# A change to a kernel

A Trainium2 kernel in raw Bass. Each change is traced through the code before it is run; then its result is given, and at the end why.

## The inputs

The reference program's inputs, by name, type and shape:

~~~text
L0_attn_x: float32 [16, 512, 128]
L0_attn_Wq: float32 [128, 128]
L0_attn_Wk: float32 [128, 128]
L0_attn_Wv: float32 [128, 128]
L0_attn_Wo: float32 [128, 128]
L0_attn_W_down_kv: float32 [128, 32]
L0_attn_W_up_k: float32 [32, 128]
L0_attn_W_up_v: float32 [32, 128]
L0_ffn_wq: float32 [128, 128]
L0_ffn_wk: float32 [128, 128]
L0_ffn_wv: float32 [128, 128]
L0_ffn_wo: float32 [128, 128]
L0_ffn_w_router: float32 [128, 8]
L0_ffn_wg: float32 [8, 128, 384]
L0_ffn_wu: float32 [8, 128, 384]
L0_ffn_wd: float32 [8, 384, 128]
L0_ffn_g1: float32 [128]
L0_ffn_g2: float32 [128]
~~~

## The kernel

This version passes the check below. Parts that the changes do not touch are left out, as marked.

~~~python
from contextlib import ExitStack
import numpy as np
import concourse.bass as bass
# ... lines 4 to 9 stand in the diff
P = 128
BATCH, SEQ, D = 16, 512, 128
HEADS, HD = 16, 8
QT = SEQ // P
LATENT = 32
# ... lines 15 to 24 stand in the diff
TERMS = 6
# ... lines 26 to 29 left out
Q_UP, K_DOWN, Q_DOWN, K_UP = range(4)
STACKS = {DECAYED: [Q_UP, Q_DOWN, K_DOWN, K_UP], CAUSAL: [Q_UP, K_DOWN]}
SPLIT_AT = {DECAYED: [(1, 2), (1, 5), (1, 8), (1, 11)], CAUSAL: [(1, 5), (2, 2)]}
NEAR_LOADS = 3
# ... lines 34 to 49 stand in the diff
    eng.wait_ge(sem, value)
def wait_apart(eng, passed, sem, value):
# ... lines 52 to 70 stand in the diff
    return (b, g - 2, par, ka) if ka else None
def flushed(b, g, par, ka, kp):
# ... lines 73 to 75 left out
def scored(b, g, par, ka, kp):
# ... lines 77 to 91 stand in the diff
        scaled = sb("scaled", [P, 4, SEQ])
        parts = sb("parts", [P, 4, 3, SEQ], BF16)
        values = [sb(f"values{i}", [P, QT, HEADS, HD + 1]) for i in range(2)]
        decay = sb("decay", [P, 2 * SEQ - P])
        grow = sb("grow", [P, SEQ])
        shrink = sb("shrink", [P, SEQ])
        causal = sb("causal", [P, SEQ])
        ident = sb("ident", [P, P])
# ... lines 100 to 103 left out
        x_in = sb("x_in", [P, QT, D])
        xn = sb("xn", [P, QT, D])
        xr = sb("xr", [P, QT, D])
        x_t = sb("x_t", [P, SEQ])
# ... lines 108 to 111 left out
        o_t = x_t
        junk = sb("junk", [P, 2, SEQ], BF16)
        bn = sb("bn", [P, QT, 6])
# ... lines 115 to 117 left out
        rstd = sb("rstd", [P, QT])
        rms = sb("rms", [P, QT])
        small = sb("small", [P, 4, QT])
# ... lines 121 to 128 left out
        wq = {DECAYED: sb("wq_a", [P, D]), CAUSAL: sb("wq_f", [P, D])}
        wk = {DECAYED: sb("wk_a", [P, D]), CAUSAL: sb("wk_f", [P, D])}
        wv = {DECAYED: sb("wv_a", [P, D]), CAUSAL: sb("wv_f", [P, D])}
# ... lines 132 to 137 stand in the diff
        score_b = [pb(f"score_b{i}", [P, 2 * SEQ]) for i in range(2)]
        heads_sum = pb("heads_sum", [P, SEQ])
        bank = pb("bank", [P, SEQ])
        bank_bf = bank[:, :].bitcast(BF16)
        sp_passed, dve_passed, pool_passed = sem("sp_passed"), sem("dve_passed"), sem("pool_passed")
        consts_loaded = sem("consts_loaded")
        wkv_loaded = sem("wkv_loaded")
        dve_setup = sem("dve_setup")
# ... lines 146 to 151 stand in the diff
        bn_done = sem("bn_done")
        moments_ready = sem("moments_ready")
        chain_done = sem("chain_done")
        xn_ready = sem("xn_ready")
        xr_ready = sem("xr_ready")
        xt_made, xt_taken = sem("xt_made"), sem("xt_taken")
        q_made, q_taken = sem("q_made"), sem("q_taken")
        k_made, k_taken = sem("k_made"), sem("k_taken")
        qrot_made, qrot_taken = sem("qrot_made"), sem("qrot_taken")
        krot_made, krot_taken = sem("krot_made"), sem("krot_taken")
        v_made, v_taken = sem("v_made"), sem("v_taken")
# ... lines 163 to 169 left out
        ln_stored = sem("ln_stored")
# ... lines 171 to 179 left out
        y_made, y_taken = sem("y_made"), sem("y_taken")
# ... lines 181 to 183 left out
        y_normed = sem("y_normed")
        residual_loaded = sem("residual_loaded")
        y_ready = sem("y_ready")
        y_stored = sem("y_stored")
        block = ctx.enter_context(nc.Block())
# ... lines 189 to 195 stand in the diff
        down = y[:, 0, 0:LATENT]
        wkv, wkv_t = y[:, 1, :], y[:, 2, :]
        down_t = y[0:LATENT, 3, :]
        @block.sync
        def _(sp):
# ... lines 201 to 246 left out
            def body(b, par, ka, kp, kn):
                p, q = b + 1, b - 1
# ... lines 249 to 260 stand in the diff
                    load_max_rows(scored(b, 0, par, ka, kp))
                if ka == DECAYED:
# ... lines 263 to 269 stand in the diff
                if ka == DECAYED:
                    load_far(b, 2, par)
                if kp:
                    if kn:
# ... lines 274 to 281 stand in the diff
                    for i in range(len(STACKS[kn])):
# ... lines 283 to 289 left out
                if ka:
                    load_max_rows(scored(b, 3, par, ka, kp))
                if kn == DECAYED:
# ... lines 293 to 302 stand in the diff
            pe.wait_ge(consts_loaded, 16 * len(CONSTS))
            pe.wait_ge(dve_setup, 3)
            nc.tensor.transpose(bank[:, 0:P], wkv, ident[:, :]).then_inc(fold_made, 1)
# ... lines 306 to 308 left out
            nc.tensor.matmul(bank[:, 0:P], down_t, up_k, start=True, stop=True).then_inc(fold_made, 1)
            pe.wait_ge(fold_taken, 3)
            nc.tensor.matmul(bank[:, 0:P], down_t, up_v, start=True, stop=True).then_inc(fold_made, 1)
# ... lines 312 to 317 stand in the diff
                wait(pe, a_maxed, n - 1)
# ... lines 319 to 366 left out
            def body(b, par, ka, kp, kn):
                p, q = b + 1, b - 1
                free = [(ot_taken, 4 * b - 3) if kp else (v_taken, b + 1) if ka else (fold_taken, 4)]
                def take_bank(taken, value):
                    wait(pe, *free[0])
                    free[0] = (taken, value)
                for g in range(GROUPS):
                    now, before = finishing(b, g, par, ka, kp), flushed(b, g, par, ka, kp)
                    maxed = scored(b, g, par, ka, kp)
                    for u in range(UNITS):
# ... lines 377 to 393 left out
                        if (g, u) == (0, 12) and kn:
                            take_bank(xt_taken, p + 1)
# ... lines 396 to 402 stand in the diff
                            last.then_inc(xt_made, 1)
                        if (g, u) == (0, 15) and kn:
                            take_bank(q_taken, p + 1)
                            pe.wait_ge(xt_taken, p + 1)
# ... lines 407 to 413 stand in the diff
                            take_bank(k_taken, p + 1)
# ... lines 415 to 421 stand in the diff
                            take_bank(v_taken, p + 1)
# ... lines 423 to 451 left out
        def _(act):
# ... lines 453 to 456 left out
            def body(b, par, ka, kp, kn):
                p, q = b + 1, b - 1
                for g in range(GROUPS):
                    now, before = finishing(b, g, par, ka, kp), flushed(b, g, par, ka, kp)
                    maxed = scored(b, g, par, ka, kp)
                    for u in range(UNITS):
# ... lines 463 to 476 left out
                        if u == 6 and before:
# ... lines 478 to 480 left out
                            nc.scalar.activation(heads_t[:, :], heads_sum[:, :], ACT.Copy).then_inc(pv_taken, 1)
                        if u == 5 and maxed:
                            mb, mg, _, kind = maxed
# ... lines 484 to 490 stand in the diff
                        if (g, u) == (0, 13) and kn:
                            act.wait_ge(xt_made, p + 1)
                            wait(act, v_made, p)
# ... lines 494 to 511 left out
                        if (g, u) == (2, 13) and kn:
                            act.wait_ge(v_made, p + 1)
                            wait(act, pv_done, 16 * b)
                            act.wait_ge(dve_setup, 8)
                            nc.scalar.activation(values[1 - par][:, :, :, 0:HD],
                                                 bank[:, :].rearrange("p (t h d) -> p t h d", t=QT, h=HEADS),
# ... lines 518 to 524 stand in the diff
        def _(dve):
            def link(n, ins):
                ins.then_inc(dve_setup, 1)
                dve.wait_ge(dve_setup, n)
# ... lines 529 to 532 left out
            link(3, nc.vector.tensor_tensor(wkv, wk_in, wv_in, ALU.add))
# ... lines 534 to 540 stand in the diff
                w3 = w[:, :].rearrange("p (h d) -> p h d", d=HD)
                nc.vector.tensor_scalar(rot[:, :, 0:half], w3[:, :, half:HD], -1.0, None, ALU.mult)
                last = nc.vector.tensor_copy(rot[:, :, half:HD], w3[:, :, 0:half])
            link(6, last)
# ... lines 545 to 557 stand in the diff
                            dve.wait_ge(k_made, p + 1)
# ... lines 559 to 562 left out
                            dve.wait_ge(scaled_ready, 4 * (p + 1))
# ... lines 564 to 570 stand in the diff
                              .then_inc(y_taken, 1)
# ... lines 572 to 595 left out
                        if (g, u) == (0, 7) and kn:
# ... lines 597 to 604 stand in the diff
                            last.then_inc(xn_ready, 1)
# ... lines 606 to 633 left out
                        if (g, u) == (1, 13) and kn == CAUSAL:
                            dve.wait_ge(k_made, p + 1)
# ... lines 636 to 642 stand in the diff
                            for i, (sg, su) in enumerate(SPLIT_AT[kn]):
                                if (g, u) == (sg, su + 1):
                                    dve.wait_ge(part0_ready, tensors_before(p, kn) + i + 1)
# ... lines 646 to 667 left out
        def _(pool):
# ... lines 669 to 705 left out
            def body(b, par, ka, kp, kn):
                p, q = b + 1, b - 1
                for g in range(GROUPS):
# ... lines 709 to 712 left out
                    for u in range(UNITS):
# ... lines 714 to 737 left out
                        if (g, u) == (0, 7) and kn == CAUSAL:
                            wait_apart(pool, pool_passed, chain_done, prep_chain(p, kn) + 6)
                            wait_apart(pool, pool_passed, xn_ready, p + 1)
                            wait_apart(pool, pool_passed, xt_made, p)
                            nc.gpsimd.tensor_tensor(xr[:, :, :], xn[:, :, :],
# ... lines 743 to 753 stand in the diff
                            for i, (sg, su) in enumerate(SPLIT_AT[kn]):
                                if (g, u) == (sg, su + 3):
                                    wait_apart(pool, pool_passed, part1_ready, tensors_before(p, kn) + i + 1)
# ... lines 757 to 771 left out
def experts_program(nc, t):
    ctx = ExitStack()
    with ctx:
        def sb(name, shape, dt=F32):
            return ctx.enter_context(nc.sbuf_tensor(name, shape, dt))
        def pb(name, shape, dt=F32):
            return ctx.enter_context(nc.psum_tensor(name, shape, dt))
        def sem(name):
            return ctx.enter_context(nc.semaphore(name))
        w_gate = sb("w_gate", [P, EXPERTS, HIDDEN])
        w_up = sb("w_up", [P, EXPERTS, HIDDEN])
        w_down = sb("w_down", [P, EXPERTS, HC, D])
# ... lines 784 to 786 left out
        lower = sb("lower", [P, EXPERTS, EXPERTS])
        half = sb("half", [P, QT])
# ... lines 789 to 791 left out
        x1 = [sb(f"x1_{i}", [P, QT, D]) for i in range(2)]
# ... lines 793 to 796 left out
        bn = sb("h_bn", [P, QT, 6])
        mom = sb("h_moments", [P, QT, 2])
# ... lines 799 to 804 left out
        top = sb("top", [P, QT])
# ... lines 806 to 810 left out
        total = sb("total", [P, QT])
        gate_ps = [pb(f"gate_ps{i}", [P, SEQ]) for i in range(2)]
        up_ps = [pb(f"up_ps{i}", [P, SEQ]) for i in range(2)]
        down_ps = [pb(f"down_ps{i}", [P, QT, D]) for i in range(2)]
# ... lines 815 to 821 stand in the diff
        rms_chain = sem("rms_chain")
# ... lines 823 to 838 left out
        block = ctx.enter_context(nc.Block())
# ... lines 840 to 842 left out
            return tensor[n].rearrange("(t p) d -> p t d", p=P)
# ... lines 844 to 852 stand in the diff
            sp.dma_start(eye[:, :], t["ident"]).then_inc(weights_loaded, 16)
            sp.dma_start(g2[:, :], t["g2"].rearrange("(d a) -> d a", a=1)).then_inc(weights_loaded, 16)
            sp.dma_start(router[:, :], t["w_router"]).then_inc(weights_loaded, 16)
            sp.dma_start(lower[:, :, :], t["lower"]).then_inc(weights_loaded, 16)
            sp.dma_start(h_in[0][:, :, :], rows(t["h"], 0)).then_inc(h_loaded, 16)
            sp.dma_start(w_gate[:, :, :], t["wg"].rearrange("x d h -> d x h")).then_inc(weights_loaded, 16)
            sp.dma_start(w_up[:, :, :], t["wu"].rearrange("x d h -> d x h")).then_inc(weights_loaded, 16)
            sp.dma_start(w_down[:, :, :, :], t["wd"].rearrange("x (c p) d -> p x c d", p=P))\
              .then_inc(weights_loaded, 16)
            def body(n, par, more):
                real = not (isinstance(n, int) and n < 0)
                if real:
                    wait_apart(sp, sp_passed, out_ready, n - 1)
                    wait_apart(sp, sp_passed, x1_loaded, 16 * n)
                    sp.dma_start(x1[par][:, :, :], rows(t["x1"], n)).then_inc(x1_loaded, 16)
                if more and real:
                    wait_apart(sp, sp_passed, down_taken, EXPERTS * n)
                    wait_apart(sp, sp_passed, h_loaded, 16 * (n + 1))
                    sp.dma_start(h_in[1 - par][:, :, :], rows(t["h"], n + 1)).then_inc(h_loaded, 16)
                if real:
                    wait_apart(sp, sp_passed, out_ready, n + 1)
                    sp.dma_start(rows(t["out"], n), acc[par][:, :, :]).then_inc(out_stored, 16)
            run_groups(sp, body)
            wait_apart(sp, sp_passed, out_stored, 16 * BATCH)
# ... lines 877 to 922 left out
        def _(act):
            act.wait_ge(weights_loaded, 16 * NW)
            def body(n, par, more):
                real = not (isinstance(n, int) and n < 0)
                for x in range(EXPERTS):
                    if x == 2 and more:
                        act.wait_ge(ht_made, n + 2)
                        wait(act, down_made, EXPERTS * n)
                        nc.scalar.activation(h_t[1 - par][:, :], turn_ps[:, :], ACT.Copy, scale=g2[:, 0:1])\
                          .then_inc(ht_taken, 1)
                    if x == 5 and more:
                        act.wait_ge(route_a, 2 * (n + 2))
                        wait(act, route_b, ROUTE * (n + 1))
                        nc.scalar.activation(e[:, :, :], e_in[:, :, :], ACT.Exp).then_inc(e_ready, 1)
                    if not real:
                        continue
                    for c in range(HC):
                        k = HC * (EXPERTS * n + x) + c
                        act.wait_ge(gate_made, k + 1)
                        wait(act, hidden_made, k - 1)
                        nc.scalar.activation(gated[(HC * x + c) % 2][:, :], gate_ps[(HC * x + c) % 2][:, :], ACT.Silu)\
                          .then_inc(gate_taken, 1)
            run_groups(act, body)
# ... lines 946 to 1038 left out
        def _(pool):
            nc.gpsimd.memset(half[:, :], -0.5).then_inc(half_ready, 1)
            wait_apart(pool, pool_passed, half_ready, 1)
            def body(n, par, more):
# ... lines 1043 to 1058 left out
                if real:
# ... lines 1060 to 1062 left out
                    nc.gpsimd.tensor_tensor(rstd2[:, :], small2[:, :], half[:, :], ALU.pow).then_inc(out_chain, 1)
                    wait_apart(pool, pool_passed, out_normed, n + 1)
                    wait_apart(pool, pool_passed, x1_loaded, 16 * (n + 1))
# ... lines 1066 to 1076 stand in the diff
          "L0_ffn_wq": "wq", "L0_ffn_wk": "wk", "L0_ffn_wv": "wv", "L0_ffn_wo": "wo",
          "L0_ffn_w_router": "w_router", "L0_ffn_wg": "wg", "L0_ffn_wu": "wu", "L0_ffn_wd": "wd",
          "L0_ffn_g1": "g1", "L0_ffn_g2": "g2"}
def tables():
    i = np.arange(SEQ, dtype=np.float64)
    off = np.arange(P)[:, None] - (np.arange(2 * SEQ - P)[None, :] - (SEQ - P))
# ... lines 1083 to 1087 left out
    causal = np.zeros((P, SEQ), np.float32)
    causal[:, SEQ - P:] = np.where(rows[None, :] > rows[:, None], NEG, 0.0)
    n = np.arange(EXPERTS)
    made = {
# ... lines 1092 to 1098 stand in the diff
    import concourse.bacc as bacc
# ... lines 1100 to 1110 left out
~~~

## The check

Each version is built for the chip and then run in the instruction-level simulator with its race detector on. The run must end, and the outputs must be finite and agree with the reference within bounds. A version can fail by a data race, a semaphore race, a deadlock, NaN or inf, wrong values, a read of memory that it has not written, or a refusal by the build. The simulator fills memory that was never written with NaN and refuses most reads of bytes that still belong to an earlier tile.

## Change 1, to the kernel above

~~~diff
--- before.py
+++ after.py
@@ -4,6 +4,7 @@
 from concourse import mybir
 F32 = mybir.dt.float32
 BF16 = mybir.dt.bfloat16
+I32 = mybir.dt.int32
 ALU = mybir.AluOpType
 ACT = mybir.ActivationFunctionType
 AX = mybir.AxisListType
@@ -15,10 +16,11 @@
 EXPERTS, HIDDEN = 8, 384
 HC = HIDDEN // P
 DECAY = 0.01 * 0.01
+CLAMP = 10000.0
+SCALE = float(1.0 / (np.sqrt(np.float32(D)) + 1e-8))
 LN_EPS, RMS_EPS = 1e-5, 1e-6
 NEG = -3.0e38
 DECAYED, CAUSAL = 1, 2
-NB = 2 * BATCH
 HEADS_PER_GROUP = 4
 GROUPS = HEADS // HEADS_PER_GROUP
 UNITS = HEADS_PER_GROUP * QT
@@ -34,16 +36,6 @@
 FAR_LOADS = 2
 MAX_LOADS = {DECAYED: 6, CAUSAL: 3}
 PREP_CHAIN = {DECAYED: 2, CAUSAL: 6}
-def tensors_before(p, kind):
-    return 4 * p if kind == DECAYED else 4 * BATCH + 2 * (p - BATCH)
-def max_loads(b, g, kind):
-    s = GROUPS * b + g
-    if kind == DECAYED:
-        return 16 * MAX_LOADS[DECAYED] * (s + 1)
-    n = GROUPS * BATCH
-    return 16 * (MAX_LOADS[DECAYED] * n + MAX_LOADS[CAUSAL] * (s - n + 1))
-def prep_chain(p, kind):
-    return 2 * p if kind == DECAYED else 2 * BATCH + 6 * (p - BATCH)
 def wait(eng, sem, value):
     if isinstance(value, int) and value <= 0:
         return
@@ -52,19 +44,6 @@
     wait(eng, sem, value)
     if not isinstance(value, int):
         eng.sem_inc(passed, 1)
-def run_stream(eng, body):
-    body(-1, 1, None, None, DECAYED)
-    body(0, 0, DECAYED, None, DECAYED)
-    with eng.Fori(0, (BATCH - 2) // 2) as i:
-        body(2 * i + 1, 1, DECAYED, DECAYED, DECAYED)
-        body(2 * i + 2, 0, DECAYED, DECAYED, DECAYED)
-    body(BATCH - 1, 1, DECAYED, DECAYED, CAUSAL)
-    body(BATCH, 0, CAUSAL, DECAYED, CAUSAL)
-    with eng.Fori(0, (BATCH - 2) // 2) as i:
-        body(2 * i + BATCH + 1, 1, CAUSAL, CAUSAL, CAUSAL)
-        body(2 * i + BATCH + 2, 0, CAUSAL, CAUSAL, CAUSAL)
-    body(NB - 1, 1, CAUSAL, CAUSAL, None)
-    body(NB, 0, None, CAUSAL, None)
 def finishing(b, g, par, ka, kp):
     if g < 2:
         return (b - 1, g + 2, 1 - par, kp) if kp else None
@@ -77,15 +56,46 @@
     if g == 0:
         return (b - 1, GROUPS - 1, 1 - par, kp) if kp else None
     return (b, g - 1, par, ka) if ka else None
-def attention_program(nc, t):
+def attention_program(nc, t, decayed, sems, bounded=None):
+    batches = decayed + BATCH
+    again = "" if decayed else "_again"
+    def tensors_before(p, kind):
+        return 4 * p if kind == DECAYED else 4 * decayed + 2 * (p - decayed)
+    def max_loads(b, g, kind):
+        s, n = GROUPS * b + g, GROUPS * decayed
+        if kind == DECAYED:
+            return 16 * MAX_LOADS[DECAYED] * (s + 1)
+        return 16 * (MAX_LOADS[DECAYED] * n + MAX_LOADS[CAUSAL] * (s - n + 1))
+    def prep_chain(p, kind):
+        return PREP_CHAIN[DECAYED] * (p if kind == DECAYED else decayed) + \
+            (0 if kind == DECAYED else PREP_CHAIN[CAUSAL] * (p - decayed))
+    def run_stream(eng, body):
+        body(-1, 1, None, None, DECAYED if decayed else CAUSAL)
+        for kind, first in ((DECAYED, 0), (CAUSAL, decayed)):
+            if kind == DECAYED and not decayed:
+                continue
+            body(first, 0, kind, DECAYED if first else None, kind)
+            if first == 0:
+                body(1, 1, kind, kind, kind)
+                body(2, 0, kind, kind, kind)
+                first = 2
+            pairs = (BATCH - 2 - first % BATCH) // 2
+            with eng.Fori(0, pairs) as i:
+                body(2 * i + first + 1, 1, kind, kind, kind)
+                body(2 * i + first + 2, 0, kind, kind, kind)
+            first += 2 * pairs + 1
+            body(first, 1, kind, kind, CAUSAL if kind == DECAYED else None)
+        body(batches, 0, None, CAUSAL, None)
     ctx = ExitStack()
     with ctx:
         def sb(name, shape, dt=F32):
-            return ctx.enter_context(nc.sbuf_tensor(name, shape, dt))
+            return ctx.enter_context(nc.sbuf_tensor(name + again, shape, dt))
         def pb(name, shape, dt=F32):
-            return ctx.enter_context(nc.psum_tensor(name, shape, dt))
+            return ctx.enter_context(nc.psum_tensor(name + again, shape, dt))
         def sem(name):
-            return ctx.enter_context(nc.semaphore(name))
+            if name not in sems:
+                sems[name] = nc.alloc_semaphore(name)
+            return sems[name]
         near = [sb(f"near{i}", [P, 2, HEADS, SEQ], BF16) for i in range(2)]
         far = sb("far", [P, 2, HEADS, SEQ], BF16)
         probs = sb("probs", [P, UNITS, SEQ + P])
@@ -132,6 +142,8 @@
         wo = {DECAYED: sb("wo_a", [P, D]), CAUSAL: sb("wo_f", [P, D])}
         wq_rot = sb("wq_rot", [P, HEADS, HD])
         wk_rot = sb("wk_rot", [P, HEADS, HD])
+        ones = sb("ones", [P, 1])
+        squares = sb("squares", [P, 2])
         def stacked(par, k):
             return near[par][:, k, :, :] if k < 2 else far[:, k - 2, :, :]
         score_a = [pb(f"score_a{i}", [P, SEQ]) for i in range(2)]
@@ -146,6 +158,7 @@
         pool_setup = sem("pool_setup")
         fold_made = sem("fold_made")
         fold_taken = sem("fold_taken")
+        squares_summed = sem("squares_summed")
         ones_loaded = sem("ones_loaded")
         rope_loaded = sem("rope_loaded")
         x_loaded = sem("x_loaded")
@@ -189,7 +202,8 @@
         CONSTS = [(ident, t["ident"]), (g1, t["g1"].rearrange("(d a) -> d a", a=1)),
                   (wq[DECAYED], t["Wq"]), (wo[DECAYED], t["Wo"]),
                   (wq[CAUSAL], t["wq"]), (wk[CAUSAL], t["wk"]), (wv[CAUSAL], t["wv"]),
-                  (wo[CAUSAL], t["wo"]), (grow, t["grow"]), (shrink, t["shrink"]),
+                  (wo[CAUSAL], t["wo"]), (grow, t["grow" if decayed else "cosines"]),
+                  (shrink, t["shrink" if decayed else "sines"]),
                   (decay, t["decay"]), (causal, t["causal"])]
         wk_in, wv_in = xr[:, 0, :], xr[:, 1, :]
         up_k, up_v = xr[0:LATENT, 2, :], xr[0:LATENT, 3, :]
@@ -249,12 +263,12 @@
                 if kn:
                     wait_apart(sp, sp_passed, xn_ready, p)
                     wait_apart(sp, sp_passed, y_ready, b - 1)
-                    if kn == CAUSAL:
-                        wait_apart(sp, sp_passed, y_stored, 16 * (p - BATCH + 1))
-                    src = t["x"][p] if kn == DECAYED else t["x1"][p - BATCH]
+                    if kn == CAUSAL and decayed:
+                        wait_apart(sp, sp_passed, y_stored, 16 * (p - decayed + 1))
+                    src = t["x"][p] if kn == DECAYED else t["x1"][p - decayed]
                     sp.dma_start(x_in[:, :, :], src.rearrange("(t p) d -> p t d", p=P)).then_inc(x_loaded, 16)
                 if kn == CAUSAL and ka == DECAYED:
-                    wait_apart(sp, sp_passed, k_taken, BATCH)
+                    wait_apart(sp, sp_passed, k_taken, decayed)
                     sp.dma_start(grow[:, :], t["cosines"]).then_inc(rope_loaded, 16)
                     sp.dma_start(shrink[:, :], t["sines"]).then_inc(rope_loaded, 16)
                 if kp:
@@ -263,7 +277,7 @@
                     load_far(b, 1, par)
                 if kn == CAUSAL:
                     wait_apart(sp, sp_passed, xn_ready, p + 1)
-                    sp.dma_start(t["ln_x1"][p - BATCH].rearrange("(t p) d -> p t d", p=P), xn[:, :, :])\
+                    sp.dma_start(t["ln_x1"][p - decayed].rearrange("(t p) d -> p t d", p=P), xn[:, :, :])\
                       .then_inc(ln_stored, 16)
                 if ka:
                     load_max_rows(scored(b, 1, par, ka, kp))
@@ -274,8 +288,8 @@
                         wait_apart(sp, sp_passed, xn_ready, p + 1)
                     wait_apart(sp, sp_passed, y_ready, q)
                     if kp == CAUSAL:
-                        wait_apart(sp, sp_passed, ln_stored, 16 * (q - BATCH + 1))
-                    src = t["x"][q] if kp == DECAYED else t["ln_x1"][q - BATCH]
+                        wait_apart(sp, sp_passed, ln_stored, 16 * (q - decayed + 1))
+                    src = t["x"][q] if kp == DECAYED else t["ln_x1"][q - decayed]
                     sp.dma_start(residual[:, :, :], src.rearrange("(t p) d -> p t d", p=P))\
                       .then_inc(residual_loaded, 16)
                 if kn:
@@ -293,10 +307,10 @@
                     load_far(p, 0, 1 - par)
                 if kp:
                     wait_apart(sp, sp_passed, y_ready, q + 1)
-                    dst = t["x1"][q] if kp == DECAYED else t["h"][q - BATCH]
+                    dst = t["x1"][q] if kp == DECAYED else t["h"][q - decayed]
                     sp.dma_start(dst.rearrange("(t p) d -> p t d", p=P), y[:, :, :]).then_inc(y_stored, 16)
             run_stream(sp, body)
-            wait_apart(sp, sp_passed, y_stored, 16 * NB)
+            wait_apart(sp, sp_passed, y_stored, 16 * batches)
             wait_apart(sp, sp_passed, ln_stored, 16 * BATCH)
         @block.tensor
         def _(pe):
@@ -312,6 +326,11 @@
             pe.wait_ge(fold_taken, 4)
             pe.wait_ge(dve_setup, 8)
             pe.wait_ge(ones_loaded, 48)
+            if decayed:
+                pe.wait_ge(dve_setup, 9)
+                nc.tensor.matmul(score_a[1][0:1, 0:2], ones[:, :], squares[:, :], start=True, stop=True)\
+                  .then_inc(squares_summed, 1)
+                pe.wait_ge(dve_setup, 10)
             def score_for_max(b, par, kind, g, u):
                 j, qt = divmod(u, QT)
                 h, n = HEADS_PER_GROUP * g + j, 64 * b + UNITS * g + u
@@ -396,7 +415,7 @@
                             if kn == DECAYED:
                                 pe.wait_ge(xn_ready, p + 1)
                             else:
-                                pe.wait_ge(xr_ready, p - BATCH + 1)
+                                pe.wait_ge(xr_ready, p - decayed + 1)
                             src = xn if kn == DECAYED else xr
                             for qt in range(QT):
                                 last = nc.tensor.transpose(bank[:, P * qt:P * (qt + 1)], src[:, qt, :], ident[:, :])
@@ -407,7 +426,7 @@
                             nc.tensor.matmul(bank[:, :], wq[kn][:, :], x_t[:, :], start=True, stop=True)\
                               .then_inc(q_made, 1)
                         if (g, u) == (1, 1) and kn == CAUSAL:
-                            take_bank(qrot_taken, p - BATCH + 1)
+                            take_bank(qrot_taken, p - decayed + 1)
                             nc.tensor.matmul(bank[:, :], wq_rot[:, :, :].rearrange("p h d -> p (h d)"), x_t[:, :],
                                              start=True, stop=True).then_inc(qrot_made, 1)
                         if (g, u) == ((1, 1) if kn == DECAYED else (1, 12)) and kn:
@@ -415,7 +434,7 @@
                             nc.tensor.matmul(bank[:, :], wk[kn][:, :], x_t[:, :], start=True, stop=True)\
                               .then_inc(k_made, 1)
                         if (g, u) == (1, 15) and kn == CAUSAL:
-                            take_bank(krot_taken, p - BATCH + 1)
+                            take_bank(krot_taken, p - decayed + 1)
                             nc.tensor.matmul(bank[:, :], wk_rot[:, :, :].rearrange("p h d -> p (h d)"), x_t[:, :],
                                              start=True, stop=True).then_inc(krot_made, 1)
                         if (g, u) == (2, 12) and kn:
@@ -484,7 +503,7 @@
                             s = GROUPS * mb + mg
                             act.wait_ge(maxt_made, s + 1)
                             if not (isinstance(mb, int) and s == 0):
-                                kb = DECAYED if isinstance(mb, int) and s <= GROUPS * BATCH else kind
+                                kb = DECAYED if isinstance(mb, int) and s <= GROUPS * decayed else kind
                                 act.wait_ge(max_rows_loaded, max_loads(mb, mg - 1, kb))
                             nc.scalar.activation(max_t[:, :], bank_bf[0:3 * HEADS_PER_GROUP, 0:SEQ], ACT.Copy)\
                               .then_inc(maxt_taken, 1)
@@ -518,7 +537,7 @@
                                                  ACT.Copy).then_inc(v_taken, 1)
                         if (g, u) == (3, 0) and kp:
                             act.wait_ge(oo_made, q + 1)
-                            act.wait_ge(v_made, min(p + 1, NB) if isinstance(p, int) else p + 1)
+                            act.wait_ge(v_made, min(p + 1, batches) if isinstance(p, int) else p + 1)
                             nc.scalar.activation(o_t[:, :], bank[:, :], ACT.Copy).then_inc(oo_taken, 1)
             run_stream(act, body)
         @block.vector
@@ -534,7 +553,7 @@
             dve.wait_ge(consts_loaded, 16 * len(CONSTS))
             link(4, nc.vector.tensor_copy(ident_bf[:, :], ident[:, :]))
             nc.vector.tensor_scalar(wq[DECAYED][:, :], wq[DECAYED][:, :],
-                                    float(1.0 / (np.sqrt(np.float32(D)) + 1e-8)), None, ALU.mult)
+                                    SCALE, None, ALU.mult)
             link(5, nc.vector.tensor_scalar(wq[CAUSAL][:, :], wq[CAUSAL][:, :], HD ** -0.5, None, ALU.mult))
             half = HD // 2
             for rot, w in ((wq_rot, wq[CAUSAL]), (wk_rot, wk[CAUSAL])):
@@ -545,13 +564,26 @@
             nc.vector.memset(heads_sum[:, :], 0.0)
             link(7, nc.vector.memset(values[0][:, :, :, :], 1.0))
             link(8, nc.vector.memset(values[1][:, :, :, :], 1.0))
+            if decayed:
+                nc.vector.memset(ones[:, :], 1.0)
+                dve.wait_ge(fold_taken, 4)
+                for i, w in enumerate((wq[DECAYED], wk[DECAYED])):
+                    last = nc.vector.tensor_tensor_reduce(out=junk[:, i, 0:D], in0=w[:, :], in1=w[:, :], scale=1.0,
+                                                          scalar=0.0, op0=ALU.mult, op1=ALU.add,
+                                                          accum_out=squares[:, i:i + 1])
+                link(9, last)
+                dve.wait_ge(squares_summed, 1)
+                link(10, nc.vector.tensor_copy(squares[0:1, :], score_a[1][0:1, 0:2]))
+                link(11, nc.vector.tensor_tensor(squares[0:1, 0:1], squares[0:1, 0:1], squares[0:1, 1:2], ALU.mult))
+                link(12, nc.vector.tensor_scalar(bounded[:, :], squares[0:1, 0:1], float((CLAMP / 2 / D) ** 2), None,
+                                                 ALU.is_lt))
             def body(b, par, ka, kp, kn):
                 p, q = b + 1, b - 1
                 for g in range(GROUPS):
                     before = flushed(b, g, par, ka, kp)
                     for u in range(UNITS):
                         if (g, u) == (1, 3) and kn == CAUSAL:
-                            dve.wait_ge(qrot_made, p - BATCH + 1)
+                            dve.wait_ge(qrot_made, p - decayed + 1)
                             nc.vector.tensor_tensor(scaled[:, 2, :], bank[:, :], shrink[:, :], ALU.mult)\
                               .then_inc(qrot_taken, 1)
                         if (g, u) == (1, 3) and kn == DECAYED:
@@ -564,7 +596,7 @@
                             dve.sem_inc(k_taken, 1)
                         if (g, u) == (3, 3) and kp == CAUSAL:
                             dve.wait_ge(y_made, q + 1)
-                            dve.wait_ge(y_stored, 16 * q)
+                            wait(dve, y_stored, 16 * q)
                             dve.wait_ge(residual_loaded, 16 * (q + 1))
                             nc.vector.tensor_tensor(y[:, :, :].rearrange("p t d -> p (t d)"), bank[:, :],
                                                     residual[:, :, :].rearrange("p t d -> p (t d)"), ALU.add)\
@@ -597,8 +629,8 @@
                             wait_apart(dve, dve_passed, chain_done, prep_chain(p, kn) + 2)
                             wait(dve, xt_made, p)
                             if kn == CAUSAL:
-                                wait(dve, ln_stored, 16 * (p - BATCH))
-                                wait(dve, xr_ready, p - BATCH)
+                                wait(dve, ln_stored, 16 * (p - decayed))
+                                wait(dve, xr_ready, p - decayed)
                             for i in range(QT):
                                 last = nc.vector.tensor_scalar(xn[:, i, :], x_in[:, i, :], moments[:, i, 0:1],
                                                                rstd[:, i:i + 1], ALU.subtract, ALU.mult)
@@ -636,7 +668,7 @@
                             nc.vector.tensor_tensor(scaled[:, 1, :], bank[:, :], grow[:, :], ALU.mult)\
                               .then_inc(k_taken, 1)
                         if (g, u) == (2, 0) and kn == CAUSAL:
-                            dve.wait_ge(krot_made, p - BATCH + 1)
+                            dve.wait_ge(krot_made, p - decayed + 1)
                             nc.vector.tensor_tensor(scaled[:, 3, :], bank[:, :], shrink[:, :], ALU.mult)\
                               .then_inc(krot_taken, 1)
                         if kn:
@@ -743,11 +775,11 @@
                                                     rms[:, :].unsqueeze(2).to_broadcast([P, QT, D]), ALU.mult)\
                               .then_inc(xr_ready, 1)
                         if (g, u) == (1, 3) and kn == CAUSAL:
-                            wait_apart(pool, pool_passed, qrot_taken, p - BATCH + 1)
+                            wait_apart(pool, pool_passed, qrot_taken, p - decayed + 1)
                             nc.gpsimd.tensor_tensor(scaled[:, 0, :], scaled[:, 0, :], scaled[:, 2, :], ALU.add)\
                               .then_inc(scaled_ready, 1)
                         if (g, u) == (2, 1) and kn == CAUSAL:
-                            wait_apart(pool, pool_passed, krot_taken, p - BATCH + 1)
+                            wait_apart(pool, pool_passed, krot_taken, p - decayed + 1)
                             nc.gpsimd.tensor_tensor(scaled[:, 1, :], scaled[:, 1, :], scaled[:, 3, :], ALU.add)\
                               .then_inc(scaled_ready, 1)
                         if kn:
@@ -815,7 +847,7 @@
         turn_ps = pb("turn_ps", [P, SEQ])
         logits = pb("logits", [P, QT, EXPERTS])
         weights_loaded = sem("weights_loaded")
-        sp_passed, dve_passed, pool_passed = sem("sp_passed"), sem("dve_passed"), sem("pool_passed")
+        sp_passed, dve_passed, pool_passed = sem("moe_sp_passed"), sem("moe_dve_passed"), sem("moe_pool_passed")
         half_ready = sem("half_ready")
         h_loaded = sem("h_loaded")
         prep_dve = sem("prep_dve")
@@ -844,9 +876,11 @@
         def run_groups(eng, body):
             body(-1, 1, True)
             body(0, 0, True)
-            with eng.Fori(0, (BATCH - 2) // 2) as i:
-                body(2 * i + 1, 1, True)
-                body(2 * i + 2, 0, True)
+            body(1, 1, True)
+            body(2, 0, True)
+            with eng.Fori(0, (BATCH - 4) // 2) as i:
+                body(2 * i + 3, 1, True)
+                body(2 * i + 4, 0, True)
             body(BATCH - 1, 1, False)
         @block.sync
         def _(sp):
@@ -1066,11 +1100,249 @@
                     nc.gpsimd.tensor_tensor(acc[par][:, :, :], acc[par][:, :, :], x1[par][:, :, :], ALU.add)\
                       .then_inc(out_ready, 1)
             run_groups(pool, body)
+def clipped_attention_program(nc, t, sems):
+    ctx = ExitStack()
+    with ctx:
+        def sb(name, shape, dt=F32):
+            return ctx.enter_context(nc.sbuf_tensor("c_" + name, shape, dt))
+        def pb(name, shape, dt=F32):
+            return ctx.enter_context(nc.psum_tensor("c_" + name, shape, dt))
+        def sem(name):
+            return ctx.enter_context(nc.semaphore("c_" + name))
+        ident = sb("ident", [P, P])
+        true_decay = sb("true_decay", [P, 2 * SEQ - P])
+        wq, wk, wv, wo = (sb(name, [P, D]) for name in ("wq", "wk", "wv", "wo"))
+        wkv = sb("wkv", [P, D])
+        w_down = sb("w_down", [P, LATENT])
+        up_k, up_v = sb("up_k", [LATENT, D]), sb("up_v", [LATENT, D])
+        half = sb("half", [P, QT])
+        x_in, xn, y, v = (sb(name, [P, QT, D]) for name in ("x_in", "xn", "y", "v"))
+        x_t, q_t, sum_t, k_t, o_t = (sb(name, [P, SEQ]) for name in ("x_t", "q_t", "sum_t", "k_t", "o_t"))
+        latent_t = sb("latent_t", [LATENT, SEQ])
+        bn, mom = sb("bn", [P, QT, 6]), sb("mom", [P, QT, 2])
+        small, rstd = sb("small", [P, QT]), sb("rstd", [P, QT])
+        q_h, k_h = sb("q_h", [HD, SEQ]), sb("k_h", [HD, SEQ])
+        v_h, o_h = sb("v_h", [P, QT, HD]), sb("o_h", [P, QT, HD])
+        o = sb("o", [P, QT, D])
+        probs = sb("probs", [P, SEQ])
+        probs_t = sb("probs_t", [P, QT, P])
+        top, total, share = sb("top", [P, 1]), sb("total", [P, 1]), sb("share", [P, 1])
+        turn_ps, q_ps, wide_ps, v_ps = (pb(name, [P, SEQ]) for name in ("turn_ps", "q_ps", "wide_ps", "v_ps"))
+        latent_ps = pb("latent_ps", [LATENT, SEQ])
+        score_ps = pb("score_ps", [P, SEQ])
+        o_ps = pb("o_ps", [P, QT, HD])
+        sp_passed, dve_passed, pool_passed = sem("sp_passed"), sem("dve_passed"), sem("pool_passed")
+        consts_loaded, weights_added, half_ready = sem("consts_loaded"), sem("weights_added"), sem("half_ready")
+        batch_free = sem("batch_free")
+        x_loaded, stats_ready, chain_done = sem("x_loaded"), sem("stats_ready"), sem("chain_done")
+        xn_ready = sem("xn_ready")
+        turned, turn_taken = sem("turned"), sem("turn_taken")
+        projected, projection_taken = sem("projected"), sem("projection_taken")
+        projections_stored, head_loaded = sem("projections_stored"), sem("head_loaded")
+        scored, softmax_steps, exped = sem("scored"), sem("softmax_steps"), sem("exped")
+        probs_turned, turned_taken = sem("probs_turned"), sem("turned_taken")
+        head_summed, head_taken, head_stored = sem("head_summed"), sem("head_taken"), sem("head_stored")
+        o_loaded = sem("o_loaded")
+        y_normed = sem("y_normed")
+        y_made, y_taken = sem("y_made"), sem("y_taken")
+        y_ready, x1_stored = sem("y_ready"), sem("x1_stored")
+        STEPS = 8
+        block = ctx.enter_context(nc.Block())
+        CONSTS = [(ident, t["ident"]), (true_decay, t["true_decay"]), (wq, t["Wq"]), (wk, t["Wk"]), (wv, t["Wv"]),
+                  (wo, t["Wo"]), (w_down, t["Down"]), (up_k, t["Up_k"]), (up_v, t["Up_v"])]
+        def each_batch(eng, before, head, after):
+            with eng.Fori(0, BATCH) as b:
+                before(b)
+                if head:
+                    with eng.Fori(0, HEADS) as h:
+                        head(b, h, b * HEADS + h)
+                after(b)
+        @block.sync
+        def _(sp):
+            for dst, src in CONSTS:
+                sp.dma_start(dst[:, :], src).then_inc(consts_loaded, 16)
+            sp.sem_inc(batch_free, 1)
+            def before(b):
+                wait_apart(sp, sp_passed, batch_free, b + 1)
+                sp.dma_start(x_in[:, :, :], t["x"][b].rearrange("(t p) d -> p t d", p=P)).then_inc(x_loaded, 16)
+                wait_apart(sp, sp_passed, projection_taken, 5 * b + 5)
+                sp.dma_start(t["kept_q"], q_t[:, :]).then_inc(projections_stored, 16)
+                sp.dma_start(t["kept_k"], k_t[:, :]).then_inc(projections_stored, 16)
+                sp.dma_start(t["kept_v"].rearrange("(t p) d -> p t d", p=P), v[:, :, :])\
+                  .then_inc(projections_stored, 16)
+                wait_apart(sp, sp_passed, projections_stored, 48 * b + 48)
+            def head(b, h, n):
+                sp.dma_start(q_h[:, :], t["kept_q"].rearrange("(h d) s -> h d s", d=HD)[h]).then_inc(head_loaded, 16)
+                sp.dma_start(k_h[:, :], t["kept_k"].rearrange("(h d) s -> h d s", d=HD)[h]).then_inc(head_loaded, 16)
+                sp.dma_start(v_h[:, :, :], t["kept_v"].rearrange("(t p) (h d) -> h p t d", p=P, d=HD)[h])\
+                  .then_inc(head_loaded, 16)
+                wait_apart(sp, sp_passed, head_taken, n + 1)
+                sp.dma_start(t["kept_o"].rearrange("(t p) (h d) -> h p t d", p=P, d=HD)[h], o_h[:, :, :])\
+                  .then_inc(head_stored, 16)
+                wait_apart(sp, sp_passed, head_stored, 16 * n + 16)
+            def after(b):
+                sp.dma_start(o[:, :, :], t["kept_o"].rearrange("(t p) d -> p t d", p=P)).then_inc(o_loaded, 16)
+                wait_apart(sp, sp_passed, y_ready, b + 1)
+                sp.dma_start(t["x1"][b].rearrange("(t p) d -> p t d", p=P), y[:, :, :]).then_inc(x1_stored, 16)
+                wait_apart(sp, sp_passed, x1_stored, 16 * b + 16)
+                sp.sem_inc(batch_free, 1)
+            each_batch(sp, before, head, after)
+            sp.wait_ge(x1_stored, 16 * BATCH)
+        @block.tensor
+        def _(pe):
+            pe.wait_ge(consts_loaded, 16 * len(CONSTS))
+            pe.wait_ge(weights_added, 1)
+            def before(b):
+                pe.wait_ge(xn_ready, b + 1)
+                for i in range(QT):
+                    last = nc.tensor.transpose(turn_ps[:, P * i:P * (i + 1)], xn[:, i, :], ident[:, :])
+                last.then_inc(turned, 1)
+                pe.wait_ge(turn_taken, 2 * b + 1)
+                nc.tensor.matmul(q_ps[:, :], wq[:, :], x_t[:, :], start=True, stop=True).then_inc(projected, 1)
+                nc.tensor.matmul(wide_ps[:, :], wkv[:, :], x_t[:, :], start=True, stop=True).then_inc(projected, 1)
+                pe.wait_ge(projection_taken, 5 * b + 2)
+                nc.tensor.matmul(latent_ps[:, :], w_down[:, :], sum_t[:, :], start=True, stop=True)\
+                  .then_inc(projected, 1)
+                pe.wait_ge(projection_taken, 5 * b + 3)
+                nc.tensor.matmul(wide_ps[:, :], up_k[:, :], latent_t[:, :], start=True, stop=True)\
+                  .then_inc(projected, 1)
+                for i in range(QT):
+                    last = nc.tensor.matmul(v_ps[:, P * i:P * (i + 1)], latent_t[:, P * i:P * (i + 1)], up_v[:, :],
+                                            start=True, stop=True)
+                last.then_inc(projected, 1)
+            def head(b, h, n):
+                pe.wait_ge(head_loaded, 48 * n + 48)
+                for qt in range(QT):
+                    m = QT * n + qt
+                    nc.tensor.matmul(score_ps[:, :], q_h[:, P * qt:P * (qt + 1)], k_h[:, :], start=True, stop=True)\
+                      .then_inc(scored, 1)
+                    pe.wait_ge(softmax_steps, STEPS * m + STEPS)
+                    for kt in range(QT):
+                        last = nc.tensor.transpose(turn_ps[:, P * kt:P * (kt + 1)], probs[:, P * kt:P * (kt + 1)],
+                                                   ident[:, :])
+                    last.then_inc(probs_turned, 1)
+                    pe.wait_ge(turned_taken, m + 1)
+                    for kt in range(QT):
+                        last = nc.tensor.matmul(o_ps[:, qt, :], probs_t[:, kt, :], v_h[:, kt, :],
+                                                start=(kt == 0), stop=(kt == QT - 1))
+                last.then_inc(head_summed, 1)
+            def after(b):
+                pe.wait_ge(o_loaded, 16 * b + 16)
+                for i in range(QT):
+                    last = nc.tensor.transpose(turn_ps[:, P * i:P * (i + 1)], o[:, i, :], ident[:, :])
+                last.then_inc(turned, 1)
+                pe.wait_ge(turn_taken, 2 * b + 2)
+                for i in range(QT):
+                    last = nc.tensor.matmul(wide_ps[:, P * i:P * (i + 1)], o_t[:, P * i:P * (i + 1)], wo[:, :],
+                                            start=True, stop=True)
+                last.then_inc(y_made, 1)
+            each_batch(pe, before, head, after)
+        @block.scalar
+        def _(act):
+            def before(b):
+                act.wait_ge(turned, 2 * b + 1)
+                nc.scalar.activation(x_t[:, :], turn_ps[:, :], ACT.Copy).then_inc(turn_taken, 1)
+                flat_v = v[:, :, :].rearrange("p t d -> p (t d)")
+                for i, (dst, src) in enumerate(((q_t[:, :], q_ps[:, :]), (sum_t[:, :], wide_ps[:, :]),
+                                                (latent_t[:, :], latent_ps[:, :]), (k_t[:, :], wide_ps[:, :]),
+                                                (flat_v, v_ps[:, :]))):
+                    act.wait_ge(projected, 5 * b + i + 1)
+                    nc.scalar.activation(dst, src, ACT.Copy).then_inc(projection_taken, 1)
+            def head(b, h, n):
+                for qt in range(QT):
+                    m = QT * n + qt
+                    act.wait_ge(softmax_steps, STEPS * m + 5)
+                    nc.scalar.activation(probs[:, :], probs[:, :], ACT.Exp).then_inc(exped, 1)
+                    act.wait_ge(probs_turned, m + 1)
+                    nc.scalar.activation(probs_t[:, :, :].rearrange("p t k -> p (t k)"), turn_ps[:, :], ACT.Copy)\
+                      .then_inc(turned_taken, 1)
+                act.wait_ge(head_summed, n + 1)
+                nc.scalar.activation(o_h[:, :, :], o_ps[:, :, :], ACT.Copy).then_inc(head_taken, 1)
+            def after(b):
+                act.wait_ge(turned, 2 * b + 2)
+                nc.scalar.activation(o_t[:, :], turn_ps[:, :], ACT.Copy).then_inc(turn_taken, 1)
+                act.wait_ge(y_made, b + 1)
+                nc.scalar.activation(y[:, :, :].rearrange("p t d -> p (t d)"), wide_ps[:, :], ACT.Copy)\
+                  .then_inc(y_taken, 1)
+            each_batch(act, before, head, after)
+        @block.vector
+        def _(dve):
+            dve.wait_ge(consts_loaded, 16 * len(CONSTS))
+            nc.vector.tensor_tensor(wkv[:, :], wk[:, :], wv[:, :], ALU.add).then_inc(weights_added, 1)
+            dve.wait_ge(half_ready, 1)
+            def normalise(dst, src, value, done):
+                for i in range(QT):
+                    last = nc.vector.bn_stats(bn[:, i, :], src[:, i, :])
+                last.then_inc(stats_ready, 1)
+                wait_apart(dve, dve_passed, stats_ready, 2 * value - 1)
+                for i in range(QT):
+                    last = nc.vector.bn_aggr(mom[:, i, :], bn[:, i, :])
+                last.then_inc(stats_ready, 1)
+                dve.wait_ge(chain_done, 2 * value)
+                for i in range(QT):
+                    last = nc.vector.tensor_scalar(dst[:, i, :], src[:, i, :], mom[:, i, 0:1], rstd[:, i:i + 1],
+                                                   ALU.subtract, ALU.mult)
+                last.then_inc(done, 1)
+            def before(b):
+                dve.wait_ge(x_loaded, 16 * b + 16)
+                normalise(xn, x_in, 2 * b + 1, xn_ready)
+            def head(b, h, n):
+                for qt in range(QT):
+                    m = QT * n + qt
+                    k = STEPS * m
+                    dve.wait_ge(scored, m + 1)
+                    nc.vector.tensor_scalar(probs[:, :], score_ps[:, :], SCALE, None, ALU.mult)\
+                      .then_inc(softmax_steps, 1)
+                    dve.wait_ge(softmax_steps, k + 1)
+                    nc.vector.tensor_scalar(probs[:, :], probs[:, :], -CLAMP, CLAMP, ALU.max, ALU.min)\
+                      .then_inc(softmax_steps, 1)
+                    dve.wait_ge(softmax_steps, k + 2)
+                    nc.vector.tensor_tensor(probs[:, :], probs[:, :],
+                                            true_decay[:, SEQ - P - P * qt:2 * SEQ - P - P * qt], ALU.mult)\
+                      .then_inc(softmax_steps, 1)
+                    dve.wait_ge(softmax_steps, k + 3)
+                    nc.vector.reduce_max(top[:, :], probs[:, :], AX.X).then_inc(softmax_steps, 1)
+                    dve.wait_ge(softmax_steps, k + 4)
+                    nc.vector.tensor_tensor(probs[:, :], probs[:, :], top[:, :].to_broadcast([P, SEQ]),
+                                            ALU.subtract).then_inc(softmax_steps, 1)
+                    dve.wait_ge(exped, m + 1)
+                    nc.vector.reduce_sum(total[:, :], probs[:, :], AX.X).then_inc(softmax_steps, 1)
+                    dve.wait_ge(softmax_steps, k + 6)
+                    nc.vector.reciprocal(share[:, :], total[:, :]).then_inc(softmax_steps, 1)
+                    dve.wait_ge(softmax_steps, k + 7)
+                    nc.vector.tensor_tensor(probs[:, :], probs[:, :], share[:, :].to_broadcast([P, SEQ]), ALU.mult)\
+                      .then_inc(softmax_steps, 1)
+            def after(b):
+                dve.wait_ge(y_taken, b + 1)
+                normalise(o, y, 2 * b + 2, y_normed)
+                dve.wait_ge(y_normed, b + 1)
+                nc.vector.tensor_tensor(y[:, :, :], o[:, :, :], x_in[:, :, :], ALU.add).then_inc(y_ready, 1)
+            each_batch(dve, before, head, after)
+        @block.gpsimd
+        def _(pool):
+            for used in sems.values():
+                pool.sem_clear(used)
+            nc.gpsimd.memset(half[:, :], -0.5).then_inc(half_ready, 1)
+            wait_apart(pool, pool_passed, half_ready, 1)
+            def deviation(value):
+                wait_apart(pool, pool_passed, stats_ready, 2 * value)
+                nc.gpsimd.tensor_scalar(small[:, :], mom[:, :, 1], LN_EPS, None, ALU.add).then_inc(chain_done, 1)
+                wait_apart(pool, pool_passed, chain_done, 2 * value - 1)
+                nc.gpsimd.tensor_tensor(rstd[:, :], small[:, :], half[:, :], ALU.pow).then_inc(chain_done, 1)
+            each_batch(pool, lambda b: deviation(2 * b + 1), None, lambda b: deviation(2 * b + 2))
 def sandwich_kernel(nc, t):
     t["scratch"] = nc.dram_tensor("split_terms", (2, 4, HEADS, HD, TERMS, SEQ), BF16, kind="Internal").ap()
     for name in ("x1", "ln_x1", "h"):
         t[name] = nc.dram_tensor(f"kept_{name}", (BATCH, SEQ, D), F32, kind="Internal").ap()
-    attention_program(nc, t)
+    for name, shape in (("kept_q", (D, SEQ)), ("kept_k", (D, SEQ)), ("kept_v", (SEQ, D)), ("kept_o", (SEQ, D))):
+        t[name] = nc.dram_tensor(name, shape, F32, kind="Internal").ap()
+    with nc.sbuf_tensor("scores_bounded", [1, 1], I32) as bounded:
+        sems = {}
+        attention_program(nc, t, BATCH, sems, bounded)
+        flag = nc.values_load(bounded[0:1, 0:1], skip_runtime_bounds_check_because="a comparison made it, 0 or 1")
+        with nc.If(flag < 1):
+            clipped_attention_program(nc, t, sems)
+            attention_program(nc, t, 0, sems)
     experts_program(nc, t)
 _NAMES = {"L0_attn_x": "x", "L0_attn_Wq": "Wq", "L0_attn_Wk": "Wk", "L0_attn_Wv": "Wv", "L0_attn_Wo": "Wo",
           "L0_attn_W_down_kv": "Down", "L0_attn_W_up_k": "Up_k", "L0_attn_W_up_v": "Up_v",
@@ -1092,7 +1364,7 @@
         "ident": np.eye(P), "decay": decay,
         "grow": np.broadcast_to(np.exp(DECAY * i), (P, SEQ)), "shrink": np.broadcast_to(np.exp(-DECAY * i), (P, SEQ)),
         "cosines": np.tile(np.cos(emb).T, (HEADS, 1)), "sines": np.tile(np.sin(emb).T, (HEADS, 1)),
-        "causal": causal, "lower": np.broadcast_to((n[None, :] < n[:, None]), (P, EXPERTS, EXPERTS)),
+        "causal": causal, "true_decay": np.exp(-DECAY * np.abs(off)), "lower": np.broadcast_to((n[None, :] < n[:, None]), (P, EXPERTS, EXPERTS)),
     }
     return {k: np.ascontiguousarray(v, dtype=np.float32) for k, v in made.items()}
 def kernel(**inputs):
~~~

### Trace

1. The hunks in order.
- Constants: `I32`, `CLAMP`, `SCALE` added, `NB` removed; the index helpers and `run_stream` move inside `attention_program`, with `decayed` for `BATCH`; trips 1 and 2 are peeled.
- `sem` now uses `nc.alloc_semaphore` through `sems`; new SBUF `ones` [128,1], `squares` [128,2]; new semaphore `squares_summed`.
- Sync, PE, ACT, DVE, Pool bodies: `BATCH` to `decayed`, `NB` to `batches`; one `dve.wait_ge(y_stored, ...)` becomes `wait`.
- PE setup: a matmul into `score_a[1][0:1, 0:2]`. DVE setup: memset of `ones`, two `tensor_tensor_reduce`, links 9 to 12, `bounded`.
- Experts: three semaphores renamed, trips 1 and 2 peeled.
- New `clipped_attention_program`; `sandwich_kernel` loads `bounded` and runs the fallback under `nc.If(flag < 1)`; new table `true_decay`.

2. `run_stream` with decayed = 16. `body(-1,1,None,None,DECAYED)`. DECAYED: body 0 (kp None), 1, 2, then first = 2, pairs = (16-2-2)//2 = 6, loop b = 3..14, first = 15, `body(15,1,D,D,CAUSAL)`. CAUSAL: `body(16,0,C,D,C)`, pairs = 7, b = 17..30, `body(31,1,C,C,None)`, `body(32,0,None,C,None)`. Order and parities equal the old stream. `tensors_before`, `max_loads` and `prep_chain` give the old values: prep_chain(17, CAUSAL) = 32 + 6 = 38 both ways. `run_groups`: -1, 0, 1, 2, 3..14, 15, each batch once.

3. Does peeling change the counts? `wait_apart` adds `sem_inc(passed, 1)` only for register values, and no printed line waits on a passed semaphore. For b = 1, 2 the values become positive integers or are skipped at 0 or below, where the wait was trivially met. `kb` for mb = 1: s = 4..7 is at most 64, so DECAYED, equal to `kind`. The waits keep their meaning.

4. Are the inputs of the reduce written and ordered? `wq[DECAYED]` is scaled on DVE before link 5, and links 5 to 8 lie between that write and the read. `wk[DECAYED]` is not in `CONSTS`; it is presumably the folded product, and `dve.wait_ge(fold_taken, 4)` precedes the read. The lines that write it are left out. `junk[:, i, 0:D]` is disjoint for i = 0, 1 and is only written; later DVE users follow link 9.

5. Does `dve_setup >= 9` cover everything the matmul reads? It reads `ones` and both columns of `squares`. The increment sits on the second reduce; the memset and first reduce precede it on the same queue, which the Trainium skill, "PSUM — Partial Sum Buffer", states is strict FIFO for VectorE. That is issue order; the same page speaks of completion only for the instruction carrying the increment, so cover of the earlier two writes rests on in-order retirement on one engine. Both reduces seed with `scalar=0.0` and write separate columns. How the builder splits an `accum_out` instruction, and where the increment lands, is not printed.

6. Matmul legality: stationary `ones` K = 128, M = 1; moving [128,2]; output [1,2] fp32 at partition 0 with `start=True`. It fits one bank. `score_a[1]` has no earlier printed user. DVE waits `squares_summed >= 1`, copies out at link 10, overwriting `squares[0:1, :]` after the matmul that read it completed. PE waits `dve_setup >= 10` before any score matmul, so the bank is free again.

7. Deadlock in the setup? DVE waits `fold_taken >= 4`, which needs PE's fold matmuls; of DVE these need only `dve_setup >= 3`, besides the constants and ACT's `fold_taken` in the printed lines. PE then passes 8, `ones_loaded` 48, 9; DVE reaches 9 without further PE work. Other waiters on `dve_setup` (3, 8) count single-engine increments in order. No cycle forms.

8. Links 11 and 12: both inputs of the multiply start at partition 0; each link waits for its predecessor. `is_lt` writes 1 or 0 into the int32 `bounded`. `values_load` stands after the block; DVE itself has waited for 12, while the other engines' loads depend on the ordering at the block's end, which is not printed. The same boundary orders the experts' read of `t["h"]`, where `sp` waits `y_stored` 512 first.

9. Which branch runs? Threshold (10000/2/128)^2 = 39.06^2, about 1526. The product is |Wq|²/128 times |wk|². With entries of variance 1/128, |Wq|² is about 128, the first factor about 1; even |wk|² of several hundred stays below 1526. With unit-variance weights it would exceed it. The input scale is not given, so the fallback is traced as well.

10. Fallback resources. Semaphores: about 60 to 70 persistent, plus 29 with prefix `c_`, plus those of the experts, below the 256 on the core, of which some are reserved. PSUM: four wide tiles, `latent_ps`, `score_ps`, `o_ps` make 7 banks. The first program's SBUF is released before; its growth is 16 bytes per partition, and the total cannot be formed from the printed lines. Names carry `c_` or `_again`, so none collide with `attention_program`.

11. Fallback counts, batch 0. `projected` 1..5 pairs with `projection_taken`: PE waits 2 before reading `sum_t`, 3 before reading `latent_t` and rewriting `wide_ps` (copied at 2). ACT reads `q_ps` while PE writes `wide_ps`, another bank. `softmax_steps` has 8 increments per m: ACT waits 8m+5, PE 8m+8. `score_ps` for m+1 is written after PE's wait 8m+8. DVE rewrites `probs` after `scored` m+2, whose matmul follows the wait on `turned_taken` m+1. `normalise` value 1: `stats_ready` 1, 2, `chain_done` 1, 2; value 32 ends at 64. All match.

12. Fallback DMAs. `head_loaded` gathers three DMAs and PE waits the full 48n+48; the next head's loads follow `head_taken` and `head_stored`. `o_ps` is rewritten only after those loads. `x_in` is reloaded after `x1_stored`. The `kept_v` gather moves 32-byte runs, 512 descriptors, far under the limit in the Trainium skill, "DMA: Bandwidth & Descriptors". `sem_clear` of `sems` follows the first block and precedes the third, ordered by block ends only; these run only if the flag is 0.

13. Second pass with decayed = 0: bodies -1, 0, 1, 2, 3..14, 15, 16 with CAUSAL; the `y_stored` wait on loading `x1` is dropped since the clipped program ends on `x1_stored`; q = 0 skips its wait. The left-out lines may hold waits such as `rope_loaded` that this pass never meets; they cannot be judged.

14. Weighing. No printed line gives a certain fault on the main path, whose stream and counts equal the old ones. Open risks, in order: a build refusal of the new constructs (`tensor_tensor_reduce`, int32 compare output, blocks and nested `Fori` under `nc.If`), the ordering of `values_load`, then the fallback if taken. The riskiest new access is the matmul into `score_a[1]` and its read, closed by `dve.wait_ge(squares_summed, 1)` and `pe.wait_ge(dve_setup, 10)`. The forecast is a pass.

Verdict before the run: it passes the check (chance of passing: 62 in 100).

### Result

The version failed with a data race.

~~~text
RaceCondition: Single-core race (core 0)
WRITE(w_gate) without proper synchronization with prior op READ(scores_bounded) which is Activation_sequencer instruction #7107, but this WRITE is only synchronized with Activation_sequencer instructions through #7105. The current op is SDMA packets on HWDGE queue of SP (qSPDynamicHW) engines 0,1,2,3,4,5,6,7,8,9,10,11,12,13,14,15 (#1227 on engine 0).
Prior Instruction I-16833 : ACT TensorLoad out=[R[Activation_tmp_load_scores_bounded_16831]] in=[dt.int32@scores_bounded_set:[[1, 1], [1, 1]]] 
Current Instruction I-26206 :  SP DMACopy out=[dt.float32@w_gate_set:[[3072, 128], [384, 8], [1, 384]]] in=[dt.float32@in_wg_set:[[384, 128], [49152, 8], [1, 384]]] queue=qSPDynamicHW mode=Copy oob_is_err=True cce_op=AluOpType.bypass single_packet=False ant_dge_precooked=True  update:S[weights_loaded]+=16
~~~

## Trying a fix

The message sets SP's DMA into `w_gate` against a prior ACT read of `scores_bounded`, instruction #7107; SP is ordered behind ACT only through #7105. The read is ACT's register load from `nc.values_load(bounded[0:1, 0:1], ...)`, issued after the attention block. The added `with nc.sbuf_tensor("scores_bounded", [1, 1], I32) as bounded:` closes before `experts_program(nc, t)`, so its bytes are free again and `w_gate`, the first SBUF tensor there, likely takes them. With the fallback skipped, SP can do its own load and branch, then issue the `w_gate` DMA while ACT has not loaded. A repair must order all the loads before the reuse, or prevent the reuse. Keeping the tensor allocated through the experts program prevents it for every engine's load, whatever lands first in SBUF.

~~~diff
--- before.py
+++ after.py
@@ -1344,5 +1344,5 @@
             clipped_attention_program(nc, t, sems)
             attention_program(nc, t, 0, sems)
-    experts_program(nc, t)
+        experts_program(nc, t)
 _NAMES = {"L0_attn_x": "x", "L0_attn_Wq": "Wq", "L0_attn_Wk": "Wk", "L0_attn_Wv": "Wv", "L0_attn_Wo": "Wo",
           "L0_attn_W_down_kv": "Down", "L0_attn_W_up_k": "Up_k", "L0_attn_W_up_v": "Up_v",
~~~

No tensor of the experts program can now share bytes with `scores_bounded`, so a late load on any engine meets no later write. Both attention programs already run inside this allocation. The experts start a few bytes higher; their three large weight tensors take 36 KiB per partition, so space should suffice. The remaining risk is a fault the race hid: semaphores kept by `nc.alloc_semaphore`, the peeled experts stream, or the fallback if another input takes it. A pass is likelier. Chance of passing: 80 in 100.

The patched version passed the check.

The pass confirms that keeping `scores_bounded` allocated removes the overlap with `w_gate`; the patched version was not run on a chip. The patch cures the fault, adds no wait and keeps the whole change. It gives up only the reuse of the flag's few bytes by the experts program. The pass does not show the fallback at work, so its paths are not proven, and the printed code shows no second place to mend.

## Why change 1 failed

The Trainium skill, "Trainium Architecture — The Big Picture", has engines run independently, ordered only by semaphores. Before the change, the reused bytes were accessed inside the block, likely covered by its end.

A chip is exposed too (not run): should the DMA land first, ACT reads weight bits as the flag, and a weight whose bits compare below 1 sends it into the fallback without SP.

The trace in hindsight. Step 8 asked only whether `values_load` follows the write: "the other engines' loads depend on the ordering at the block's end". It never asked who next writes those bytes. Step 1 summarised `sandwich_kernel` as "loads `bounded` and runs the fallback", dropping the scope of the `with`. Step 10 noted "The first program's SBUF is released before", yet did not apply release and reuse to `bounded`. Step 14 listed "the ordering of `values_load`" as an open risk without following it, and its "The riskiest new access is the matmul into `score_a[1]`" named the wrong access.

The printed code showed the pieces: `experts_program(nc, t)` is dedented out of the `with`, the load lies outside any `nc.Block()`, and SP's opening DMAs have no wait. The trace never looked for a block end between the load and the experts; with the flag at 1 none is printed.

Step 10 also miscounts: the `c_` semaphores number 31, not 29, which changes nothing. The 16 bytes per partition that it gives as growth are sizes of tensors: 12 for `ones` and `squares`, and only with the 4 of `bounded`, which is not released with the first program, 16.

To carry over. When a change adds a `values_load` from a scoped SBUF tensor outside a block, find where that scope ends and which later tensor can take its bytes. On the path where the `nc.If` body is skipped, either a wait or a barrier must order that tensor's first write after every other engine's load, or the reuse must be prevented, for example by a scope that encloses the later program.
